# A change to a kernel

A Trainium2 kernel in Tile for eight cores. Each change is traced through the code before it is run; then its result is given, and at the end why.

## The inputs

From the reference program:

~~~python
kernel_name = 'mk_conv_seq_d2_conv_nchw96_r2_13c71b'
~~~

The reference program's inputs, by name, type and shape, before any split over the cores:

~~~text
x: bfloat16 [16, 48, 32, 32]
L0_conv_fc1_w: bfloat16 [48, 48]
L0_conv_fc1_b: bfloat16 [48]
L0_conv_fc1_s: bfloat16 [48]
L0_conv_fc1_t: bfloat16 [48]
L0_conv_ew: bfloat16 [96, 96]
L0_conv_eb: bfloat16 [96]
L0_conv_es: bfloat16 [96]
L0_conv_et: bfloat16 [96]
L0_conv_fc2_w: bfloat16 [48, 96]
L0_conv_fc2_b: bfloat16 [48]
L0_conv_fc2_s: bfloat16 [48]
L0_conv_fc2_t: bfloat16 [48]
L1_conv_w_f: bfloat16 [192, 96, 3, 3]
L1_conv_b_f: bfloat16 [192]
L1_conv_w_b: bfloat16 [192, 96, 3, 3]
L1_conv_b_b: bfloat16 [192]
L1_conv_w_proj: bfloat16 [48, 96]
L1_conv_gamma: bfloat16 [48]
L1_conv_beta: bfloat16 [48]
~~~

## The kernel

This version passes the check below. Lines that stand in the diff are not repeated here, as marked.

~~~python
import numpy as np
from concourse import mybir
import concourse.bass as bass
F32 = mybir.dt.float32
BF = mybir.dt.bfloat16
U32 = mybir.dt.uint32
U16 = mybir.dt.uint16
AF = mybir.ActivationFunctionType
OP = mybir.AluOpType
AX = mybir.AxisListType
def input_shard_spec():
    return {"x": (("core_a", "core_b", "hbm"), None, None, None)}
def _consts():
    p = np.arange(128)
    eye = np.eye(128, dtype=np.float32)
    off = {}
    cols = []
    n = 0
    def put(name, a):
        nonlocal n
        off[name] = (n, n + a.shape[1])
        cols.append(a.astype(np.float32))
        n += a.shape[1]
    put("I", eye)
    put("IH", 0.5 * eye)
    put("IQ", 0.25 * eye)
    put("ONE", np.ones((128, 128)))
    i2 = (p[:, None] % 64 == np.arange(64)[None]).astype(np.float32)
    put("NEG", -64.0 * i2)
    put("I2", i2)
    put("BO", -0.5 * (p[:, None] // 64 == p[None] // 64))
    put("MK", np.repeat((p[:, None] % 8 == np.arange(8)[None]).astype(np.float32), 64, axis=1))
    sel = np.zeros((128, 8, 128), np.float32)
    for q in range(128):
        sel[q, (q % 64) // 8, (q // 64) * 64:(q // 64) * 64 + 64] = 1
    nA = n
    put("SEL", sel.reshape(128, 1024))
    r = np.zeros((128, 2, 128), np.float32)
    r[np.arange(48), 0, np.arange(48)] = 1
    r[np.arange(48), 1, 64 + np.arange(48)] = 1
    put("R", r.reshape(128, 256))
    cb = np.concatenate(cols, 1)
    import ml_dtypes
    cb = cb.astype(ml_dtypes.bfloat16)
    cmb = ((p[:, None] % 64 == p[None] % 64) & (p[:, None] % 64 < 48)) / 16.0
    cf = np.concatenate([eye, (p % 64)[:, None], cmb], 1).astype(np.float32)
    return cb, off, cf, nA
def kernel(tc, ins, outs):
    nc = tc.nc
    out = outs[0][:, :, :, :]
    pe, act, dve, pool, sp = nc.tensor, nc.scalar, nc.vector, nc.gpsimd, nc.sync
    ET = mybir.EngineType
    cbn, off, cfn, nA = _consts()
    cbd = nc.inline_tensor(cbn, "kcb")
    cfd = nc.inline_tensor(cfn, "kcf")
    idd = [nc.dram_tensor("idx_scratch%d" % i, (2, 4096), BF) for i in range(2)]
# ... lines 57 to 68 stand in the diff
        sp.dma_start(out=x2[0:48].rearrange("c b h w -> c b (h w)"), in_=xs)
        act.dma_start(out=x2[48:96].rearrange("c b h w -> c b (h w)"), in_=xs)
        cb = cp.tile([128, cbn.shape[1]], BF, name="cb")
        fw = cp.tile([48, 48], BF, name="fw")
        cf = cp.tile([128, cfn.shape[1]], F32, name="cf")
        prm = {}
        late = []
        def pcol(name, key, rows, n):
            t_ = cp.tile([128, 1], BF, name="prm_" + name)
            prm[name] = t_
            if len(rows) == 2:
                dve.memset(t_[:], 0.0)
            for r0 in rows:
                sp.dma_start(out=t_[r0:r0 + n], in_=ins[key].unsqueeze(1))
        x1 = cp.tile([128, 32, 2, 34], BF, name="x1")
        hs = cp.tile([128, 32, 2, 34], BF, name="hs")
        WX = cp.tile([128, 3, 4, 128], BF, name="WX")
        WH = cp.tile([128, 3, 4, 128], BF, name="WH")
        BT = cp.tile([128, 2, 8, 128], BF, name="BT")
        WcT = cp.tile([98, 3, 128], BF, name="WcT")
        xw = cp.tile([98, 2, 8, 2, 64], BF, name="xw")
        F = cp.tile([96, 2, 128], BF, name="F")
        PJ = cp.tile([128, 2, 128], BF, name="PJ")
        xn = cp.tile([128, 2, 8, 48], F32, name="xn")
        ysb = cp.tile([128, 2, 16, 32], BF, name="ysb")
        xg = cp.tile([128, 2, 16, 32], BF, name="xg")
        dm = cp.tile([128, 512], BF, name="dm")
        wpj = cp.tile([48, 128], BF, name="wpj")
# ... lines 97 to 102 stand in the diff
        pcol("ft", "L0_conv_fc1_t", (0,), 48)
        sp.dma_start(out=cb[:, 0:nA], in_=cbd[:, 0:nA])
        sp.dma_start(out=cf[:], in_=cfd[:])
        ewt = cp.tile([96, 96], BF, name="ewt")
        sp.dma_start(out=ewt[:], in_=ins["L0_conv_ew"])
        pcol("es", "L0_conv_es", (0,), 96)
        pcol("eb", "L0_conv_eb", (0,), 96)
        pcol("et", "L0_conv_et", (0,), 96)
        wraw = cp.tile([128, 4 * 864], BF, name="wraw")
        for d, k in enumerate(("L1_conv_w_f", "L1_conv_w_b")):
            src = ins[k].rearrange("(g o) i a b -> o g (i a b)", g=4)
            dst = wraw[:].rearrange("p (g f) -> p g f", g=4)
            sp.dma_start(out=dst[64 * d:64 * d + 48], in_=src)
        sp.dma_start(out=cb[:, nA:], in_=cbd[:, nA:])
        f2w = cp.tile([48, 96], BF, name="f2w")
        sp.dma_start(out=f2w[:], in_=ins["L0_conv_fc2_w"])
        pcol("s2", "L0_conv_fc2_s", (0, 64), 48)
        pcol("b2", "L0_conv_fc2_b", (0, 64), 48)
        pcol("t2", "L0_conv_fc2_t", (0, 64), 48)
# ... lines 122 to 127 stand in the diff
        def P(name, n=128):
            return prm[name][0:n]
        I = C("I")
        IF = cf[:, 0:128]
        jcol = cf[:, 128:129]
        CMB = cf[:, 129:257]
        warm = pw_pool.tile([128, 512], F32, name="warm")
        def dummy(k=1, n=208):
            for _ in range(k):
                pe.matmul(warm[:, 0:n], lhsT=dm[:, 0:128], rhs=dm[:, 0:n], start=True, stop=True)
        whl = cp.tile([96, 3, 98], BF, name="whl")
        Cc = wp.tile([112, 64], F32, name="Cc")
        dve.memset(whl[:, 1, 96:98], 0.0)
# ... lines 141 to 148 stand in the diff
        pool.memset(F[:].rearrange("p a b -> p (a b)").bitcast(U32), 0)
        pool.memset(x1[32:64].rearrange("p a b c -> p (a b c)").bitcast(U32), 0x3F003F00)
        pool.memset(PJ[:].rearrange("p a b -> p (a b)").bitcast(U32), 0)
        pool.memset(ysb[96:128].rearrange("p a b c -> p (a b c)").bitcast(U32), 0)
        def pads(t_):
            v_ = t_[:].rearrange("p s b w -> p (s b) w")
            pool.memset(v_[0:128, :, 0:34:33], 0.0)
        dummy(k=18)
        x2v = x2[:].rearrange("c b (wr r) (wc k) -> c b wr r wc k", wr=4, wc=4)
        WR = [(0, 3), (1, 2)]
        def xwcopy(hf, w, fn):
            for b in range(2):
                o_ = xw[0:96, hf, 4 * b:4 * b + 4, w, :].rearrange("p q (r k) -> p r q k", r=8)
                fn(o_, x2v[:, b, WR[hf][w]])
        xwcopy(0, 0, dve.tensor_copy)
        xwcopy(0, 1, act.copy)
        xwcopy(1, 0, pool.tensor_copy)
        xwcopy(1, 1, pool.tensor_copy)
        pads(x1)
        pads(hs)
        weffb = cp.tile([48, 49], F32, name="weffb")
        dve.tensor_scalar(weffb[:, 0:48], fw[:], P("fs", 48), None, OP.mult)
        dve.tensor_scalar(weffb[:, 48:49], P("fb", 48), P("fs", 48), P("ft", 48), OP.mult, OP.add)
        whm = cp.tile([48, 98], BF, name="whm")
        dve.tensor_copy(whm[:, 0:48], weffb[:, 0:48])
        dve.tensor_copy(whm[:, 96:97], weffb[:, 48:49])
        dve.tensor_tensor(whm[:, 48:96], weffb[:, 0:48], whm[:, 0:48], OP.subtract)
        dve.tensor_tensor(whm[:, 97:98], weffb[:, 48:49], whm[:, 96:97], OP.subtract)
        pw = ps("pw")
        pe.matmul(pw[0:98, 0:48], lhsT=whm[:], rhs=I[0:48, 0:48], start=True, stop=True)
        W1T = cp.tile([98, 48], BF, name="W1T")
        act.copy(W1T[:], pw[0:98, 0:48])
        def pair_ap(hf, p, k=98):
            return xw[0:k, hf, p].rearrange("p w n -> p (w n)")
        ss = cp.tile([128, 2, 8], F32, name="ss")
# ... lines 184 to 191 stand in the diff
            for p in range(8):
                pe.matmul(ndv[:, p], lhsT=pair_ap(hf, p), rhs=W1T[:], start=(p == 0), stop=True, skip_group_check=True)
            sq = wp.tile([128, 384], F32, name="sq")
# ... lines 195 to 201 stand in the diff
            dve.tensor_scalar(sqv[:, hf], ss[:, hf], 1e24, 1.0, OP.mult, OP.min)
            act.activation(mx[:, hf], mx[:, hf], AF.Sqrt)
            Dq = wp.tile([128, 8, 64], BF, name="Dq")
# ... lines 205 to 268 stand in the diff
        for j in (0, 2):
            pool.tensor_copy(whl[:, j, 96:97], bA[:])
            pool.tensor_tensor(whl[:, j, 97:98], bA[:], whl[:, j, 96:97], OP.subtract)
        ibs, v8s, i8s = [], [], []
        OH1 = cp.tile([128, 8, 512], BF, name="OH1")
        idxB = cp.tile([128, 2, 8, 512], BF, name="idxB")
        Ds = [None, None]
        idxTs = [None, None]
        for hf in range(2):
            v8s.append(cp.tile([128, 8, 8], F32, name="v8_%d" % hf))
# ... lines 279 to 291 stand in the diff
            idxT = wp.tile([128, 64], BF, name="idxT")
            act.copy(idxT[:], pi[:, 0:64])
            sp.dma_start(out=idd[hf][:, :].rearrange("w (q n) -> (w q) n", n=64), in_=idxT[:])
            idxTs[hf] = idxT
        def idx_bcast(hf, p0, p1):
            for w in range(2):
                srcd = idd[hf][w:w + 1, 512 * p0:512 * p1].to_broadcast([64, 512 * (p1 - p0)])
                sp.dma_start(out=idxB[64 * w:64 * w + 64, hf, p0:p1].rearrange("p a b -> p (a b)"), in_=srcd)
        def make_D(hf):
            D = wp.tile([128, 8, 64], BF, name="D")
            dve.tensor_tensor(D[:], idxTs[hf][:].unsqueeze(1).to_broadcast([128, 8, 64]),
                              C("MK").rearrange("p (a b) -> p a b", a=8), OP.mult)
            Ds[hf] = D
        pf = [None]
# ... lines 306 to 312 stand in the diff
        be2 = cp.tile([112, 1], F32, name="be2")
        def proj_weights():
            pj = ps("pj")
            pe.matmul(pj[:, 0:48], lhsT=wpj[:], rhs=C("IH")[0:48, 0:48], start=True, stop=True)
            act.copy(PJ[0:48, 0, 0:48], pj[0:48, 0:48])
            act.copy(PJ[64:112, 0, 64:112], pj[64:112, 0:48])
            act.copy(PJ[0:48, 1, 64:112], pj[0:48, 0:48])
# ... lines 320 to 326 stand in the diff
                for d in range(2):
                    r = slice(64 * d, 64 * d + 48)
                    src = wraw[r, o0:o0 + 432].rearrange("p (i k) -> p i k", k=9)[:, :, 3 + kw]
                    pe.matmul(pl[r, g * 48:g * 48 + 48], lhsT=src, rhs=C(sc)[r, 64 * d:64 * d + 48], start=True, stop=True)
            plv = pl[:, 0:192].rearrange("p (g o) -> p g o", g=4)
            act.copy(Wd[0:48, kw, :, 0:48], plv[0:48])
# ... lines 333 to 345 stand in the diff
            def add(eng, cost, fn, *a):
                ops.append((eng, cost, fn, a))
            hm = wp.tile([96, 2, 8, 64], BF, name="hm")
# ... lines 349 to 368 stand in the diff
                if modes[p] == "P":
                    OH = wp.tile([128, 512], BF, name="OH", bufs=4)
                    dve.tensor_scalar(OH[:], st["pbc", p][:], jcol, None, OP.is_equal)
                elif modes[p] == "S":
                    OH = wp.tile([128, 512], BF, name="OH", bufs=4)
                    dve.tensor_scalar(OH[:], idxB[:, hf, p], jcol, None, OP.is_equal)
                else:
# ... lines 376 to 390 stand in the diff
                if p % 2 == 0 and w == 0:
                    st["gl", p // 2] = wp.tile([96, 2, 2, 512], BF, name="gl")
                act.activation(st["gl", p // 2][:, p % 2, w], st["pg", p, w][0:96, :], AF.Gelu)
            def tree(q, lvl):
                gl = st["gl", q][:].rearrange("p a b n -> p (a b) n")
                if lvl == 0:
                    t1 = st["t1"] = wp.tile([96, 4, 256], BF, name="t1")
                    dve.tensor_tensor(t1[:], gl[:, :, 0:256], gl[:, :, 256:512], OP.max)
                elif lvl == 1:
                    t1 = st["t1"]
                    t2 = st["t2"] = wp.tile([96, 4, 128], BF, name="t2")
                    dve.tensor_tensor(t2[:], t1[:, :, 0:128], t1[:, :, 128:256], OP.max)
                else:
                    t2 = st["t2"]
                    t3 = st["t2"][:].rearrange("p (a b) n -> p a b n", a=2)
                    dve.tensor_tensor(hm[:, :, 2 * q:2 * q + 2].rearrange("p w a n -> p a w n"),
                                      t3[:, :, :, 0:64], t3[:, :, :, 64:128], OP.max)
            def selfmax(w):
                dve.tensor_tensor(hm[:, w].rearrange("p q n -> p (q n)"), hm[:, w].rearrange("p q n -> p (q n)"), gs[:, w], OP.max)
            def fc2(sw):
                po = ps("po")
                for k in range(2):
                    w = k ^ sw
                    pe.matmul(po[:], lhsT=C("R")[0:48, 128 * k:128 * k + 128],
                              rhs=xw[0:48, hf, :, w], start=(k == 0), stop=False, skip_group_check=True)
                for k in range(2):
                    w = k ^ sw
                    pe.matmul(po[:], lhsT=F[:, k], rhs=hm[:, w].rearrange("p q n -> p (q n)"), start=False, stop=(k == 1), skip_group_check=True)
                st["po", sw] = po
            def fc2_ev(sw, k, b):
                wr = WR[hf][k ^ sw]
                rows = slice(64 * k, 64 * k + 48)
                src = st["po", sw][rows, 256 * b:256 * b + 256].rearrange("p (q r k) -> p r q k", q=4, r=8)
                if k == 0:
                    dst = x1[rows, 8 * wr:8 * wr + 8, b, 1:33]
                    dst = dst.rearrange("p r (q k) -> p r q k", q=4)
                    act.activation(dst, src, AF.Identity, bias=be2[rows])
                else:
                    s0 = 31 - 8 * wr
                    dst = x1[rows, s0 - 7:s0 + 1, b, 1:33][:, ::-1]
                    dst = dst.rearrange("p r (q k) -> p r q k", q=4)
                    dve.tensor_scalar(dst, src, be2[rows], None, OP.add)
            ev_cost = {0: 358, 1: 392}
            for q in range(2):
                add("pe", 0, bt_mm, q)
                add("act", 371, bt_ev, q)
            for w in range(2):
                add("pe", 0, self_mm, w)
                add("act", 478, self_ev, w)
            return locals()
        def run(ops):
            for eng, cost, fn, a in ops:
                fn(*a)
# ... lines 444 to 483 stand in the diff
        idx_bcast(1, 0, 4)
        idx_bcast(1, 4, 8)
        H["fc2"](0)
# ... lines 487 to 498 stand in the diff
            q1.append((eng, cost, H1[name], a))
# ... lines 500 to 516 stand in the diff
            add1("dve", 335, "selfmax", w)
        add1("pe", 0, "fc2", 0)
        for b in range(2):
            for k in range(2):
                add1(("act", "dve")[k], (358, 392)[k], "fc2_ev", 0, k, b)
        n8 = len(q1)
        add1("pe", 0, "fc2", 1)
        for b in range(2):
            for k in range(2):
                add1(("act", "dve")[k], (358, 392)[k], "fc2_ev", 1, k, b)
        H0["fc2"](1)
        for p in range(8):
            H1["oh_ev"](p)
        done = [0]
        def fill(ba, bd):
            a = d = 0
            while done[0] < len(q1):
                eng, cost, fn, ar = q1[done[0]]
                if eng == "act":
                    if a + cost > ba:
                        return
                    a += cost
                elif eng == "dve":
                    if d + cost > bd:
                        return
                    d += cost
                fn(*ar)
                done[0] += 1
        st6 = cp.tile([112, 4, 6], F32, name="st6")
        yp = None
# ... lines 547 to 560 stand in the diff
            if s % 4 == 0:
                yp = ps("yp")
            yv = yp[:, 64 * (s % 4):64 * (s % 4) + 64].rearrange("p (b w) -> p b w", b=2)
            pe.matmul(yv, lhsT=PJ[0:112, 0], rhs=hs[0:112, t, :, 1:33], start=True, stop=False, skip_group_check=True)
            pe.matmul(yv, lhsT=PJ[0:112, 1], rhs=hs[0:112, 31 - t, :, 1:33], start=False, stop=True, skip_group_check=True)
        def yevac(t):
            s = t - 16
            act.copy(ysb[0:112, :, s - 3:s + 1, :].rearrange("p b s w -> p s b w"),
                     yp[0:112, 0:256].rearrange("p (s b w) -> p s b w", s=4, b=2))
            dve.bn_stats(st6[:, s // 4], yp[0:112, 0:256])
        xpart(0, 0)
        xpart(0, 1)
        for t in range(32):
            if t == 8:
                while done[0] < n8:
# ... lines 576 to 586 stand in the diff
                xpart(u, t % 2)
# ... lines 588 to 603 stand in the diff
            th = wp.tile([112, 64], F32, name="th")
            act.activation(th[:], Cc[:], AF.Tanh, scale=0.5)
            dve.scalar_tensor_tensor(hs[0:112, t, :, 1:33], og[:].rearrange(BW, b=2), 1.0, th[:].rearrange(BW, b=2), OP.add, OP.mult)
            fill(760, 700)
            if t > 16 and t % 4 == 0:
                yevac(t - 1)
            if t == 2:
                proj_weights()
            if t == 12:
                pool.memset(xg[32:64].rearrange("p b s w -> p (b s w)").bitcast(U32), 0)
                pool.memset(xg[96:128].rearrange("p b s w -> p (b s w)").bitcast(U32), 0)
                for b in range(2):
                    pool.tensor_copy(xg[0:112, b], x1[0:112, 16:32, b, 1:33])
        proj(31)
        yevac(31)
        mv = cp.tile([112, 2], F32, name="mv")
        dve.bn_aggr(mv[:], st6[:])
        msq = cp.tile([112, 1], F32, name="msq")
        dve.tensor_tensor(msq[:], mv[:, 0:1], mv[:, 0:1], OP.mult)
        dve.tensor_copy(snd[0:112, 0:1], mv[:, 0:1])
        dve.tensor_tensor(snd[0:112, 1:2], mv[:, 1:2], msq[:], OP.add)
        ally = cp.tile([128, 8, 1024], BF, name="ally")
        allx = cp.tile([128, 8, 1024], BF, name="allx")
        alls = cp.tile([128, 8, 2], F32, name="alls")
        with tc.collective(replica_groups=[list(range(8))], shared_outs=[ally[:], allx[:], alls[:]], sems=3) as cc:
            inc0 = cc.remote_dma_broadcast_einops(allx[:], xg[:].rearrange("p b s w -> p (b s w)"), remote_sem=cc.sems[0], repeat="R p f -> S p R f")
            inc1 = cc.remote_dma_broadcast_einops(ally[:], ysb[:].rearrange("p b s w -> p (b s w)"), remote_sem=cc.sems[1], repeat="R p f -> S p R f")
            inc2 = cc.remote_dma_broadcast_einops(alls[:], snd[:], remote_sem=cc.sems[2], repeat="R p f -> S p R f")
            cc.wait_inc(cc.sems[0], 16, acquire=[allx[:]])
            cc.wait_inc(cc.sems[1], 16, acquire=[ally[:]])
            cc.wait_inc(cc.sems[2], 16, acquire=[alls[:]])
        ssum = cp.tile([128, 2], F32, name="ssum")
        dve.tensor_reduce(ssum[:], alls[:].rearrange("p r f -> p f r"), AX.X, OP.add)
        pst = ps("pst")
        pe.matmul(pst[:, 0:2], lhsT=CMB, rhs=ssum[:], start=True, stop=True)
        gst = cp.tile([128, 2], F32, name="gst")
        dve.tensor_copy(gst[:], pst[:, 0:2])
        va = cp.tile([128, 4], F32, name="va")
        dve.tensor_tensor(va[:, 0:1], gst[:, 0:1], gst[:, 0:1], OP.mult)
        dve.tensor_tensor(va[:, 1:2], gst[:, 1:2], va[:, 0:1], OP.subtract)
        dve.tensor_scalar(va[:, 1:2], va[:, 1:2], 1e-5, None, OP.add)
        pool.tensor_tensor(va[:, 2:3], va[:, 1:2], mh[:], OP.pow)
        sb = cp.tile([128, 2], F32, name="sb")
        dve.tensor_tensor(sb[:, 0:1], va[:, 2:3], P("ga"), OP.mult)
        dve.tensor_tensor(va[:, 3:4], sb[:, 0:1], gst[:, 0:1], OP.mult)
        dve.tensor_tensor(sb[:, 1:2], P("be"), va[:, 3:4], OP.subtract)
        ov = out.rearrange("(r b) c h w -> c r b (h w)", r=8)
        for r in range(8):
            yr = wp.tile([112, 1024], BF, name="yr")
            act.activation(yr[:], ally[0:112, r], AF.Relu, scale=sb[0:112, 0:1], bias=sb[0:112, 1:2])
            fr = wp.tile([112, 2, 16, 32], BF, name="fr")
            dve.tensor_tensor(fr[0:48].rearrange("p b s w -> p (b s w)"), yr[0:48], allx[0:48, r], OP.add)
            for b in range(2):
                a0 = yr[64:112, 512 * b:512 * b + 512].rearrange("p (s w) -> p s w", s=16)
                a1 = allx[64:112, r, 512 * b:512 * b + 512].rearrange("p (s w) -> p s w", s=16)
                dve.tensor_tensor(fr[64:112, b][:, ::-1], a0, a1, OP.add)
            sp.dma_start(out=ov[:, r, :, 512:1024], in_=fr[0:48].rearrange("p b s w -> p b (s w)"))
            sp.dma_start(out=ov[:, r, :, 0:512], in_=fr[64:112].rearrange("p b s w -> p b (s w)"))
~~~

## The check

Each version is built for the chip and then run in the instruction-level simulator with its race detector on. The run must end, and the outputs must be finite and agree with the reference within bounds. A version can fail by a data race, a semaphore race, a deadlock, NaN or inf, wrong values, a read of memory that it has not written, or a refusal by the build. The simulator fills memory that was never written with NaN and refuses most reads of bytes that still belong to an earlier tile. Tile gives a tile its slot at its first write; tiles of one tag take their slots in the order in which the code first writes them, while other ready work may be reordered; a deadlock over slots is found when the kernel is built. The race detector takes semaphore waits and drains, with what follows from them, as order. Queue order serves between TensorE's matmuls and transposes, except in the row-tile case below; on another engine it does not order a compute instruction's write after an earlier compute instruction's read, whatever the distance. It also counts as data races, when nothing orders them, two engines on one PSUM bank and 32-partition quadrant, reads included; two matmuls from different row tiles of one tiling mode into one bank and quadrant; and two Pool instructions in which different Q7 cores both read or both write the same 16 partitions, the cores being counted from each operand's start partition. A wait on an engine's compute instruction covers its earlier compute instructions. Most reads of SBUF or PSUM bytes last written under another tensor's name are refused, padding included.

## Change 1, to the kernel above

~~~diff
--- before.py
+++ after.py
@@ -57,12 +57,17 @@
     ins = {k: v[tuple(slice(None) for _ in v.shape)] for k, v in ins.items()}
     x = ins["x"]
     with tc.tile_pool(name="c", bufs=1) as cp, tc.tile_pool(name="w", bufs=2) as wp, \
-            tc.tile_pool(name="z", bufs=2, space=bass.MemoryType.PSUM) as zp, \
+            tc.tile_pool(name="za", bufs=2, space=bass.MemoryType.PSUM) as zap, \
+            tc.tile_pool(name="zb", bufs=2, space=bass.MemoryType.PSUM) as zbp, \
             tc.tile_pool(name="pw", bufs=1, space=bass.MemoryType.PSUM) as pw_pool, \
-            tc.tile_pool(name="ps", bufs=5, space=bass.MemoryType.PSUM) as pp, \
+            tc.tile_pool(name="ps", bufs=3, space=bass.MemoryType.PSUM) as pp, \
             tc.manual_schedule(engines={ET.PE, ET.Activation, ET.DVE, ET.Pool, ET.SP}):
         def ps(name):
             return pp.tile([128, 512], F32, name=name, tag="w")
+        def psa(name):
+            return zap.tile([128, 512], F32, name=name, tag="za")
+        def psb(name):
+            return zbp.tile([128, 512], F32, name=name, tag="zb")
         act.preload_act_table_set("sqrt_and_others")
         x2 = cp.tile([96, 2, 32, 32], BF, name="x2")
         xs = x.rearrange("b c h w -> c b (h w)")
@@ -97,6 +102,8 @@
         snd = cp.tile([128, 2], F32, name="snd")
         mh = cp.tile([128, 1], F32, name="mh")
         dve.memset(dm[:], 0.0)
+        dve.memset(WX[:], 0.0)
+        dve.memset(WH[:], 0.0)
         sp.dma_start(out=fw[:], in_=ins["L0_conv_fc1_w"])
         pcol("fs", "L0_conv_fc1_s", (0,), 48)
         pcol("fb", "L0_conv_fc1_b", (0,), 48)
@@ -122,6 +129,12 @@
         dve.memset(wpj[:], 0.0)
         sp.dma_start(out=wpj[:].rearrange("o (d c) -> o d c", d=2)[:, :, 0:48],
                      in_=ins["L1_conv_w_proj"].rearrange("o (d c) -> o d c", d=2))
+        for d, k in enumerate(("L1_conv_b_f", "L1_conv_b_b")):
+            bsrc = ins[k].rearrange("(u g o) -> u g o", u=1, g=4)
+            sp.dma_start(out=WX[48:49, 1, :, 64 * d:64 * d + 48], in_=bsrc)
+            sp.dma_start(out=WX[49:50, 1, 2, 64 * d:64 * d + 48], in_=bsrc[:, 2])
+        pcol("ga", "L1_conv_gamma", (0, 64), 48)
+        pcol("be", "L1_conv_beta", (0, 64), 48)
         def C(name, rows=slice(None)):
             a, b = off[name]
             return cb[rows, a:b]
@@ -141,8 +154,6 @@
         dve.memset(Cc[:], 0.0)
         dve.memset(snd[:], 0.0)
         dve.memset(mh[:], -0.5)
-        dve.memset(WX[:], 0.0)
-        dve.memset(WH[:], 0.0)
         pool.memset(xw[96:98].rearrange("p a b c d -> p (a b c d)").bitcast(U32), 0x3F803F80)
         pool.memset(WcT[:, :, 96:128], 0.0)
         pool.memset(BT[:, :, :, 96:128], 0.0)
@@ -184,8 +195,7 @@
         mx = cp.tile([128, 2, 8], F32, name="mx")
         rn = cp.tile([128, 2, 8], F32, name="rn")
         sqv = cp.tile([128, 2, 8], F32, name="sqv")
-        nods, sqs, Dqs, xnTs, Gs = [], [], [], [], []
-        dummy(k=3)
+        nods, sqs, Dqs, xnTs, Gs = [], [], [], [], [[], []]
         for hf in range(2):
             nd = ps("nd")
             ndv = nd[:, 0:384].rearrange("p (q c) -> p q c", q=8)
@@ -195,7 +205,6 @@
             act.activation(sq[:], nd[:, 0:384], AF.Square)
             nods.append(ndv)
             sqs.append(sq)
-            dummy(k=4)
         def norms(hf):
             dve.tensor_reduce(ss[:, hf], sqs[hf][:].rearrange("p (q c) -> p q c", q=8), AX.X, OP.add)
             dve.tensor_scalar(mx[:, hf], ss[:, hf], 1e-24, None, OP.max)
@@ -205,64 +214,66 @@
             pool.tensor_tensor(Dq[:], C("I2").unsqueeze(1).to_broadcast([128, 8, 64]),
                                sqv[:, hf].unsqueeze(2).to_broadcast([128, 8, 64]), OP.mult)
             Dqs.append(Dq)
-        norms(0)
         def normalize(hf):
             dve.reciprocal(rn[:, hf], mx[:, hf])
             for j in range(2):
                 q = slice(4 * j, 4 * j + 4)
                 dve.tensor_tensor(xn[:, hf, q], nods[hf][:, q], rn[:, hf, q].unsqueeze(2).to_broadcast([128, 4, 48]), OP.mult)
         def transp(hf):
-            pt = ps("pt")
-            ptv = pt[:].rearrange("p (q n) -> p q n", q=8)
-            xnT = wp.tile([128, 8, 64], F32, name="xnT")
+            xnT = [[wp.tile([128, 4, 64], F32, name="xnT%d%d" % (j, w)) for w in range(2)] for j in range(2)]
             for j in range(2):
-                for p in range(4 * j, 4 * j + 4):
+                pts = [(psa, psb)[j]("pt") for w in range(2)]
+                for p in range(4):
                     for w in range(2):
                         r = slice(64 * w, 64 * w + 64)
-                        pe.matmul(ptv[64 * w:64 * w + 48, p], lhsT=xn[r, hf, p, :], rhs=IF[r, r], start=True, stop=True)
+                        ptv = pts[w][:, 0:256].rearrange("p (q n) -> p q n", q=4)
+                        pe.matmul(ptv[64 * w:64 * w + 48, p], lhsT=xn[r, hf, 4 * j + p, :], rhs=IF[r, r], start=True, stop=True)
                 for w in range(2):
                     r = slice(64 * w, 64 * w + 48)
-                    q = slice(4 * j, 4 * j + 4)
-                    (act.copy if w == 0 or hf == 1 else dve.tensor_copy)(xnT[r, q], ptv[r, q])
+                    (act.copy if w == 0 or hf == 1 else dve.tensor_copy)(
+                        xnT[j][w][r], pts[w][r, 0:256].rearrange("p (q n) -> p q n", q=4))
             xnTs.append(xnT)
-        def gram_pre(hf):
-            G = zp.tile([128, 512], F32, name="G", tag="z")
-            Gv = G[:].rearrange("p (q m) -> p q m", q=8)
-            pe.matmul(Gv, lhsT=I, rhs=C("NEG").unsqueeze(1).to_broadcast([128, 8, 64]), start=True, stop=False, skip_group_check=True)
-            Gs.append(Gv)
-        def gram(hf):
-            Gv = Gs[hf]
-            pe.matmul(Gv, lhsT=C("BO"), rhs=Dqs[hf][:], start=False, stop=False, skip_group_check=True)
-            for p in range(8):
+        def gram_pre(hf, j):
+            G = (ps, psb)[hf]("G")
+            Gv = G[:, 0:256].rearrange("p (q m) -> p q m", q=4)
+            pe.matmul(Gv, lhsT=I, rhs=C("NEG").unsqueeze(1).to_broadcast([128, 4, 64]), start=True, stop=False, skip_group_check=True)
+            Gs[hf].append(Gv)
+        def gram_dq(hf, j):
+            pe.matmul(Gs[hf][j], lhsT=C("BO"), rhs=Dqs[hf][:, 4 * j:4 * j + 4], start=False, stop=False, skip_group_check=True)
+        def gram(hf, j):
+            for p in range(4):
                 for w in range(2):
-                    a = xnTs[hf][64 * w:64 * w + 48, p]
-                    pe.matmul(Gv[64 * w:64 * w + 64, p], lhsT=a, rhs=a, start=False, stop=True, skip_group_check=True)
+                    a = xnTs[hf][j][w][64 * w:64 * w + 48, p]
+                    pe.matmul(Gs[hf][j][64 * w:64 * w + 64, p], lhsT=a, rhs=a, start=False, stop=True, skip_group_check=True)
         esb = cp.tile([96, 1], F32, name="esb")
-        pe1 = warm[:, 208:512]
+        pe1 = ps("pe1")
         eT = cp.tile([48, 3, 96], F32, name="eT")
         wc = cp.tile([96, 3, 49], F32, name="wc")
         bA = cp.tile([96, 1], F32, name="bA")
-        normalize(0)
         for j in range(2):
             pe.matmul(pe1[0:48, j * 96:j * 96 + 96], lhsT=ewt[:, 48 * j:48 * j + 48], rhs=I[0:96, 0:96], start=True, stop=True)
+        dummy(k=3)
+        norms(0)
         act.copy(eT[:, 2], pe1[0:48, 0:96])
         act.copy(eT[:, 1], pe1[0:48, 96:192])
         pool.tensor_tensor(eT[:, 0], eT[:, 2], eT[:, 1], OP.subtract)
         esf = cp.tile([96, 1], F32, name="esf")
         pool.tensor_copy(esf[:], P("es", 96))
         pool.tensor_scalar(esb[:], P("eb", 96), P("es", 96), P("et", 96), OP.mult, OP.add)
-        gram_pre(0)
-        dummy(k=6)
+        normalize(0)
         norms(1)
         transp(0)
-        pe2 = warm[:, 208:512]
+        pe2 = ps("pe2")
         for j in range(3):
             pe.matmul(pe2[0:96, 49 * j:49 * j + 49], lhsT=eT[:, j], rhs=weffb[:], start=True, stop=True)
         act.activation(wc[:].rearrange("p a b -> p (a b)"), pe2[0:96, 0:147], AF.Identity, scale=esf[:])
         act.preload_act_table_set("gelu_and_others")
-        dummy(k=2)
+        for j in range(2):
+            gram_pre(0, j)
+            gram_dq(0, j)
         normalize(1)
-        gram(0)
+        for j in range(2):
+            gram(0, j)
         pool.tensor_copy(whl[:, :, 0:48], wc[:, :, 0:48])
         pool.tensor_tensor(whl[:, :, 48:96], wc[:, :, 0:48], whl[:, :, 0:48], OP.subtract)
         pool.tensor_tensor(bA[:], wc[:, 2, 48:49], esb[:], OP.add)
@@ -279,13 +290,13 @@
             i8s.append(cp.tile([128, 8, 8], U32, name="i8_%d" % hf))
         def topk(hf, p, lag=1):
             if p < 8:
-                dve.max(v8s[hf][:, p], Gs[hf][:, p])
+                dve.max(v8s[hf][:, p], Gs[hf][p // 4][:, p % 4])
             if p >= lag:
-                dve.max_index(i8s[hf][:, p - lag], v8s[hf][:, p - lag], Gs[hf][:, p - lag])
+                dve.max_index(i8s[hf][:, p - lag], v8s[hf][:, p - lag], Gs[hf][(p - lag) // 4][:, (p - lag) % 4])
         def indices(hf):
             ib = wp.tile([128, 64], BF, name="ib")
             dve.tensor_copy(ib[:], i8s[hf][:].rearrange("p a b -> p (a b)"))
-            pi = ps("pi")
+            pi = psa("pi")
             for w in range(2):
                 r = slice(64 * w, 64 * w + 64)
                 pe.matmul(pi[r, 0:64], lhsT=ib[r, :], rhs=I[r, r], start=True, stop=True)
@@ -306,7 +317,7 @@
         def fc2_weights():
             f2s = cp.tile([48, 96], BF, name="f2s")
             pool.tensor_scalar(f2s[:], f2w[:], P("s2", 48), None, OP.mult)
-            pf = ps("pf")
+            pf = psa("pf")
             pe.matmul(pf[0:96, 0:48], lhsT=f2s[:], rhs=I[0:48, 0:48], start=True, stop=True)
             act.copy(F[:, 0, 0:48], pf[0:96, 0:48])
             act.copy(F[:, 1, 64:112], pf[0:96, 0:48])
@@ -320,7 +331,7 @@
             act.copy(PJ[64:112, 1, 0:48], pj[64:112, 0:48])
         def lstm_weights(xh, kw):
             Wd = (WX, WH)[xh]
-            pl = warm[:, 208:512]
+            pl = psa("pl")
             for g in range(4):
                 o0 = g * 864 + xh * 432
                 sc = ("IH" if g != 2 else "I") if xh == 0 else ("IQ" if g != 2 else "IH")
@@ -333,13 +344,11 @@
             act.copy(Wd[64:112, kw, :, 64:112], plv[64:112])
         for p in range(10):
             topk(0, p, 2)
-        transp(1)
-        gram_pre(1)
-        gram(1)
-        pe3 = warm[:, 208:512]
+        pe3 = psa("pe3")
         for j in range(3):
             pe.matmul(pe3[0:98, 96 * j:96 * j + 96], lhsT=whl[:, j], rhs=I[0:96, 0:96], start=True, stop=True)
         act.copy(WcT[:, :, 0:96], pe3[0:98, 0:288].rearrange("p (a b) -> p a b", a=3))
+        transp(1)
         def half_ops(hf, modes):
             ops = []
             st = {}
@@ -349,20 +358,20 @@
             gs = wp.tile([96, 2, 512], BF, name="gs")
             bts = {}
             def bt_mm(q):
-                pb = ps("pbt")
+                pb = (psa, ps)[hf]("pbt")
                 for p in range(4):
                     pe.matmul(pb[:, p * 96:p * 96 + 96], lhsT=pair_ap(hf, 4 * q + p, 96), rhs=WcT[0:96, 1, 0:96], start=True, stop=True)
                 bts[q] = pb
             def bt_ev(q):
                 act.copy(BT[:, hf, 4 * q:4 * q + 4, 0:96], bts[q][:, 0:384].rearrange("p (a b) -> p a b", a=4))
             def self_mm(w):
-                pself = ps("pself")
+                pself = (psa, ps)[hf]("pself")
                 pe.matmul(pself[:].rearrange("p (q n) -> p q n", q=8), lhsT=WcT[:, 2], rhs=xw[:, hf, :, w], start=True, stop=True)
                 st["self", w] = pself
             def self_ev(w):
                 act.activation(gs[:, w], st["self", w][0:96, :], AF.Gelu)
             def oh_mm(p):
-                pb = ps("pbc")
+                pb = psa("pbc")
                 pe.matmul(pb[:], lhsT=C("SEL")[:, 128 * p:128 * p + 128], rhs=Ds[hf][:].rearrange("p a b -> p (a b)"), start=True, stop=True)
                 st["pbc", p] = pb
             def oh_ev(p):
@@ -376,15 +385,15 @@
                     OH = OH1[:, p]
                     pool.tensor_scalar(OH, idxB[:, hf, p], jcol, None, OP.is_equal)
                 st["OH", p] = OH
-            def a_mm(p):
-                for w in range(2):
+            def a_mm(p, w):
+                if p < 8:
                     pg = ps("pg")
                     pe.matmul(pg[:].rearrange("p (k n) -> p k n", k=8), lhsT=WcT[:, 0],
                               rhs=xw[:, hf, p, w].unsqueeze(1).to_broadcast([98, 8, 64]),
                               start=True, stop=False, skip_group_check=True)
                     st["pg", p, w] = pg
-            def g_mm(p):
-                for w in range(2):
+            def g_mm(p, w):
+                if p < 8:
                     r = slice(64 * w, 64 * w + 64)
                     pe.matmul(st["pg", p, w][:], lhsT=BT[r, hf, p], rhs=st["OH", p][r, :], start=False, stop=True, skip_group_check=True)
             def gelu(p, w):
@@ -444,40 +453,49 @@
         H0 = half_ops(0, "PPPPSSSS")
         run(H0["ops"])
         H = H0
-        dummy(k=4)
         indices(0)
         idx_bcast(0, 4, 8)
         make_D(0)
-        dummy(k=6)
-        H["a_mm"](0)
+        dummy(k=3)
+        for j in range(2):
+            gram_pre(1, j)
+            gram_dq(1, j)
+        H["a_mm"](0, 0)
         for p in (0, 1):
             H["oh_mm"](p)
+        H["a_mm"](0, 1)
         H["oh_ev"](0)
         H["oh_ev"](1)
-        H["g_mm"](0)
-        H["a_mm"](1)
+        H["g_mm"](0, 0)
+        H["g_mm"](0, 1)
+        H["a_mm"](1, 0)
         for p in range(8):
             if p + 2 < 4:
                 H["oh_mm"](p + 2)
             H["gelu"](p, 0)
+            H["g_mm"](p + 1, 0)
+            H["a_mm"](p + 1, 1)
             H["gelu"](p, 1)
-            if p + 1 < 8:
-                H["g_mm"](p + 1)
+            H["g_mm"](p + 1, 1)
+            if p < 2:
+                gram(1, p)
             dummy(k=2)
             if p + 2 < 8:
                 H["oh_ev"](p + 2)
-                H["a_mm"](p + 2)
-            topk(1, p)
-            if 0 <= p < 6:
-                lstm_weights(p // 3, p % 3)
-            if p == 6:
+                H["a_mm"](p + 2, 0)
+            if p >= 2:
+                topk(1, p - 2)
+            if 1 <= p < 7:
+                lstm_weights((p - 1) // 3, (p - 1) % 3)
+            if p == 7:
                 fc2_weights()
             if p % 2 == 1:
                 for l in range(3):
                     H["tree"](p // 2, l)
             if p == 6:
                 dve.tensor_scalar(be2[:], P("b2", 112), P("s2", 112), P("t2", 112), OP.mult, OP.add)
-        topk(1, 8)
+        for p in range(6, 9):
+            topk(1, p)
         for w in range(2):
             H["selfmax"](w)
         indices(1)
@@ -487,12 +505,6 @@
         for b in range(2):
             for k in range(2):
                 H["fc2_ev"](0, k, b)
-        for d, k in enumerate(("L1_conv_b_f", "L1_conv_b_b")):
-            bsrc = ins[k].rearrange("(u g o) -> u g o", u=1, g=4)
-            sp.dma_start(out=WX[48:49, 1, :, 64 * d:64 * d + 48], in_=bsrc)
-            sp.dma_start(out=WX[49:50, 1, 2, 64 * d:64 * d + 48], in_=bsrc[:, 2])
-        pcol("ga", "L1_conv_gamma", (0, 64), 48)
-        pcol("be", "L1_conv_beta", (0, 64), 48)
         H1 = half_ops(1, "GGGGGGGG")
         q1 = list(H1["ops"])
         def add1(eng, cost, name, *a):
@@ -500,17 +512,21 @@
         for k in range(2):
             for b in range(2):
                 q1.append((("act", "dve")[k], (358, 392)[k], H0["fc2_ev"], (1, k, b)))
+        add1("pe", 0, "a_mm", 0, 0)
+        add1("pe", 0, "a_mm", 0, 1)
+        add1("pe", 0, "g_mm", 0, 0)
+        add1("pe", 0, "g_mm", 0, 1)
+        add1("pe", 0, "a_mm", 1, 0)
         for p in range(8):
-            add1("pe", 0, "a_mm", p)
-            add1("pe", 0, "g_mm", p)
-            if p >= 1:
-                add1("act", 478, "gelu", p - 1, 0)
-                add1("act", 478, "gelu", p - 1, 1)
+            add1("act", 478, "gelu", p, 0)
+            add1("pe", 0, "g_mm", p + 1, 0)
+            add1("pe", 0, "a_mm", p + 1, 1)
+            add1("act", 478, "gelu", p, 1)
+            add1("pe", 0, "g_mm", p + 1, 1)
+            add1("pe", 0, "a_mm", p + 2, 0)
             if p % 2 == 0 and p >= 2:
                 for l in range(3):
                     add1("dve", (602, 335, 202)[l], "tree", p // 2 - 1, l)
-        add1("act", 478, "gelu", 7, 0)
-        add1("act", 478, "gelu", 7, 1)
         for l in range(3):
             add1("dve", (602, 335, 202)[l], "tree", 3, l)
         for w in range(2):
@@ -547,14 +563,23 @@
         BW = "p (b w) -> p b w"
         GORD = "figo"
         GW = {"i": 0, "f": 1, "g": 2, "o": 3}
-        zs = {}
+        za = {}
+        zb = {}
         def xpart(u, part):
             if part == 0:
-                zs[u] = zp.tile([128, 2, 4, 64], F32, name="z", tag="z")
-            for gi in (2 * part, 2 * part + 1):
+                za[u] = zap.tile([128, 2, 3, 64], F32, name="za", tag="za")
+            elif u % 4 == 0:
+                zb[u // 4] = zbp.tile([128, 8, 64], F32, name="zb", tag="zb")
+            for gi in ((0, 1), (2, 3))[part]:
+                if gi < 3:
+                    o_ = za[u][:, :, gi]
+                    st_ = gi == 0
+                else:
+                    o_ = zb[u // 4][:, 2 * (u % 4):2 * (u % 4) + 2]
+                    st_ = u % 4 == 0
                 for kw in (1, 0, 2):
-                    pe.matmul(zs[u][:, :, gi].rearrange("p s (b w) -> p s b w", b=2), lhsT=WX[0:112, kw, GW[GORD[gi]]],
-                              rhs=x1[0:112, 2 * u:2 * u + 2, :, kw:kw + 32], start=(kw == 1 and gi == 0), stop=False, skip_group_check=True)
+                    pe.matmul(o_.rearrange("p s (b w) -> p s b w", b=2), lhsT=WX[0:112, kw, GW[GORD[gi]]],
+                              rhs=x1[0:112, 2 * u:2 * u + 2, :, kw:kw + 32], start=(kw == 1 and st_), stop=False, skip_group_check=True)
         def proj(t):
             nonlocal yp
             s = t - 16
@@ -576,11 +601,12 @@
                     fill(1e9, 1e9)
                 xpart(4, 0)
                 xpart(4, 1)
-            z = zs[t // 2][:, t % 2]
+            z = za[t // 2][:, t % 2]
+            zo = zb[t // 8][:, t % 8]
             if t > 0:
                 for gi in range(4):
                     for kw in range(3):
-                        pe.matmul(z[:, gi].rearrange(BW, b=2), lhsT=WH[0:112, kw, GW[GORD[gi]]], rhs=hs[0:112, t - 1, :, kw:kw + 32],
+                        pe.matmul((z[:, gi] if gi < 3 else zo).rearrange(BW, b=2), lhsT=WH[0:112, kw, GW[GORD[gi]]], rhs=hs[0:112, t - 1, :, kw:kw + 32],
                                   start=False, stop=(kw == 2), skip_group_check=True)
             u = t // 2 + 1
             if u < 16 and u != 4:
@@ -588,16 +614,14 @@
             if t > 16:
                 proj(t - 1)
             dummy(k=5 if t >= 8 else 3)
-            tf = wp.tile([112, 64], F32, name="tf")
-            tig = wp.tile([112, 2, 64], F32, name="tig")
+            fig = wp.tile([112, 3, 64], F32, name="fig")
             og = wp.tile([112, 64], F32, name="og")
-            act.activation(tf[:], z[0:112, 0], AF.Tanh)
-            act.activation(tig[:], z[0:112, 1:3], AF.Tanh)
-            act.activation(og[:], z[0:112, 3], AF.Tanh)
+            act.activation(fig[:], z[0:112], AF.Tanh)
+            act.activation(og[:], zo[0:112], AF.Tanh)
             vv = wp.tile([112, 64], F32, name="vv")
             uu = wp.tile([112, 64], F32, name="uu")
-            dve.scalar_tensor_tensor(vv[:], tf[:], 1.0, Cc[:], OP.add, OP.mult)
-            dve.scalar_tensor_tensor(uu[:], tig[:, 0], 1.0, tig[:, 1], OP.add, OP.mult)
+            dve.scalar_tensor_tensor(vv[:], fig[:, 0], 1.0, Cc[:], OP.add, OP.mult)
+            dve.scalar_tensor_tensor(uu[:], fig[:, 1], 1.0, fig[:, 2], OP.add, OP.mult)
             Cc = wp.tile([112, 64], F32, name="Cc")
             dve.scalar_tensor_tensor(Cc[:], vv[:], 0.5, uu[:], OP.mult, OP.add)
             fill(480, 400)
~~~

### Trace

**1. Hunks in order.**
- PSUM pools: `z` (2) and `ps` (5) become `za` (2), `zb` (2) and `ps` (3); `pw` stays 1. New helpers `psa` and `psb`.
- The memsets of `WX` and `WH` move up; the bias DMAs and `pcol("ga")`/`pcol("be")` move up.
- Dummies move or go; `norms(0)` and `normalize(0)` move.
- `transp` uses one PSUM tile per (j, w), and `xnT` becomes four tiles.
- Gram is split into two half tiles per `hf`: `ps` for hf 0, `psb` for hf 1. `gram_dq` is separate.
- `pe1` and `pe2` go to `ps`; `pe3`, `pi`, `pf`, `pl`, `pbc` go to `psa`; `pbt` and `pself` go to `psa` for hf 0 and `ps` for hf 1.
- `a_mm` and `g_mm` work per w. The half-0 loop and the `q1` list are reordered.
- LSTM: `za` holds f, i, g; `zb` holds o for eight steps; `tf` and `tig` become `fig`.

**2. Space.** Banks: 2+2+1+3 = 8, the Trainium skill's PSUM count. `zb` `[128, 8, 64]` is 512 fp32, exactly one 2 KiB bank; `za` is 384 columns. In SBUF, `xnT` goes from 2 KiB × 2 to 4 tags × 1 KiB × 2, growth 4 KiB; `fig` equals `tf` plus `tig`. The growth is small.

Could the four `xnT` tiles share one tag? `pcol` makes many live `t_` tiles in a `bufs=1` pool that differ only by `name`, so the name sets the tag. Closed.

**3. Moved writes.** `dve.memset(WX[:], 0.0)` now precedes the DMAs into `WX[48:49, 1, ...]` and `WX[49:50, 1, 2, ...]`. Does anything erase these rows later? The old memsets are removed, and the printed weight copies write `Wd[0:48, ...]` and `Wd[64:112, ...]`. Rows 48 and 49 survive. `pcol`, `prm` and `ins` exist before the new place. The tracked write-after-write makes the DMA wait for the memset.

**4. Early `ps` slots (3).** Does any first write wait for a release that stands later on a blocked queue? `pw`, `nd0`, `nd1` fill three. `pe1` takes `pw`'s slot after `act.copy(W1T...)`. `pe2` comes after `normalize(0)` and after the `eT` copies, so two slots are due. At `gram_pre(0, j)` only `nd1` is held past this point; `pe2` is read by the `wc` activation, earlier in the code. Both G tiles therefore get slots. Even if one took `nd1`'s slot, `normalize(1)` depends on no later PE work. Closed.

**5. Early `za` and `zb`.** `transp(0)`: two `psa` tiles for j=0, two `psb` tiles for j=1, all copied out inside. `pe3` is copied out before `transp(1)`. `gram_pre(1, j)` takes both `zb` slots after `transp(1)` has emptied them, and holds them until `topk(1, 8)`. No `psb` call falls between. `zb[0]` of the LSTM is first written after that.

The `psa` tiles of half 0: `pbc` 0 and 1 are live; `oh_mm(2)` needs `oh_ev(0)`, earlier. At p=1, `oh_mm(3)` needs `oh_ev(1)`, and `pl` needs `oh_ev(2)` from p=0. Closed.

**6. Gram values and banks.** `gram_pre` has `start=True` and clears its own bank; `gram_dq` and `gram` accumulate. Row groups 0 and 64 write partitions 0:64 and 64:128 of G, different quadrants. `transp` now gives each w a bank. Only rows written (`64*w` to `64*w + 48`) are read. `topk(1, p - 2)` starts at p=2, after `gram(1, 0)` and `gram(1, 1)`. It covers 0..5, then 6, 7, 8; index 8 does only `max_index` on 7, at `Gs[1][1][:, 3]`. Complete.

**7. Half-0 loop.** Slots: pg(0,0), pg(0,1), pg(1,0) are all three. At p=0, `gelu(0,0)` frees one for `a_mm(1,1)`, and `gelu(0,1)` frees one for `a_mm(2,0)`. `g_mm(1,·)` uses `OH` 1, made before the loop; `oh_ev(p + 2)` at p serves `g_mm` at p+1. At p=6: `a_mm(7,1)` and `g_mm(7,·)`, no new `a_mm`. At p=7 index 8 is a no-op by `if p < 8`. Three slots suffice, every release being earlier in the code.

**8. Fill with `pj`.** Could `proj_weights` at t=2 find all three slots held by pg tiles whose gelu comes later? Before the loop, half 0's second `po` holds one.
- t=0: fill(480) does `bt_ev(0)`; fill(760) does `bt_ev(1)`.
- t=1: `self_ev(0)`, then `self_ev(1)`.
- t=2: `fc2_ev(1,0,0)`; then `fc2_ev(1,0,1)` and `fc2_ev(1,1,0)`. The next, 784 > 700, returns.

So at `pj` only `po` is held and no pg exists. A slot is free.

Would a strict rotation matter? Under it the old five slots would give `pj` the slot of the still-held `po` (po, bt, bt, self, self, pj). Slots come from the free pool. Closed.

**9. Later fill.** t=3 writes pg(0,0), pg(0,1), pg(1,0), then `gelu(0,0)`, then a_mm(1,1). Each fill advances one gelu. At t=8, `fill(1e9, 1e9)` empties the list, so `po` is gone before `yp` at t=17. `gl` has two buffers: `gelu(4,0)` needs tree(0), listed at p=2; `gelu(6,0)` needs tree(1), listed at p=4. The last trees 2 and 3 follow. `a_mm` 8 and 9 are no-ops.

**10. LSTM flags and indices.** For `za`, gate 0 with kw=1 clears the bank; gates 1 and 2 overwrite on clear bits. For `zb`, only `u % 4 == 0` starts, in a fresh tile; u=1..3 find their columns clear. M=128 clears all quadrants. Column `2*(u%4)+t%2` equals `t % 8`: t=0 → 0, t=13 (u=6) → 5, t=31 → 7. `fig` holds f, i, g, so `vv` uses f and `uu` uses (i+1)·g as before.

Slots: `za[2]` at t=2 follows `za[0]`'s read at t=1; `za[4]` and `za[5]` at t=8 follow reads at 5 and 7. `zb[2]` at t=15 follows `zb[0]`'s last read at t=7.

**11. New bank sharing.** At odd t, `xpart(u, 1)` writes `zb` in the bank `og` reads at the same t, for example t=1: PE writes columns 2–3 while ACT reads column 1. Is it a collision? The Trainium skill's PSUM page counts disjoint columns of one bank and quadrant as colliding. Both accesses are to one tile, and Tile's bank tracking serializes two engines on one bank within a tensor, so the read waits for the `xpart` writes. The next PE write to that bank is the recurrence at t+1, which needs `hs[t]`, hence `og`. Ordered both ways. The old kernel's `ptv` had the same pattern, with PE writing j=1 while j=0 was copied. Closed.

**12. Weighing.** No slot cycle, lost write or bad index was found. The riskiest new access is the `og` read of the eight-step `zb` bank beside `xpart`; it closes by same-tensor bank tracking and by `rhs=hs[0:112, t - 1, :, kw:kw + 32]`. Next is the three-slot `ps` pool, closed by the count at t=2. The forecast is a pass.

Verdict before the run: it passes the check (chance of passing: 83 in 100).

### Result

The version passed the check.

## Why change 1 passed

A near version deadlocked:

~~~text
concourse.bass_interp.DeadlockException: Deadlock detected!
Tile pg_524 (needed by I-525, InstMatmult from kernel.py::391) is waiting for a slot of tag 'w' of pool 'ps' (bufs=3); all of that tag's slots are held by pg_500, pg_502, pg_522.
If the tiles on a line above must be live at the same time, raise bufs= for their tag or give some of them another tag.
Core 0, ins I-527, InstMatmult from kernel.py::341 deadlocked waiting for instruction I-525, InstMatmult from kernel.py::391 to start in instruction I-527
Core 0, ins I-528, InstMatmult from kernel.py::341 deadlocked waiting for instruction I-527, InstMatmult from kernel.py::341 to start in instruction I-528
[cut]
~~~

From that version to this one (the hunks that bear on the fault; 2 others are left out):

~~~diff
--- before.py
+++ after.py
@@ -386,6 +386,6 @@
                     pool.tensor_scalar(OH, idxB[:, hf, p], jcol, None, OP.is_equal)
                 st["OH", p] = OH
-            def a_mm(p):
-                for w in range(2):
+            def a_mm(p, w):
+                if p < 8:
                     pg = ps("pg")
                     pe.matmul(pg[:].rearrange("p (k n) -> p k n", k=8), lhsT=WcT[:, 0],
@@ -461,18 +461,21 @@
             gram_pre(1, j)
             gram_dq(1, j)
-        H["a_mm"](0)
+        H["a_mm"](0, 0)
         for p in (0, 1):
             H["oh_mm"](p)
+        H["a_mm"](0, 1)
         H["oh_ev"](0)
         H["oh_ev"](1)
-        H["g_mm"](0)
-        H["a_mm"](1)
+        H["g_mm"](0, 0)
+        H["g_mm"](0, 1)
+        H["a_mm"](1, 0)
         for p in range(8):
             if p + 2 < 4:
                 H["oh_mm"](p + 2)
             H["gelu"](p, 0)
+            H["g_mm"](p + 1, 0)
+            H["a_mm"](p + 1, 1)
             H["gelu"](p, 1)
-            if p + 1 < 8:
-                H["g_mm"](p + 1)
+            H["g_mm"](p + 1, 1)
             if p < 2:
                 gram(1, p)
@@ -480,5 +483,5 @@
             if p + 2 < 8:
                 H["oh_ev"](p + 2)
-                H["a_mm"](p + 2)
+                H["a_mm"](p + 2, 0)
             if p >= 2:
                 topk(1, p - 2)
~~~

The easiest place to break was the three-slot tag `w` of pool `ps` in the half-0 loop. A `pg` tile is freed only by its gelu on ACT, and both the PE and ACT streams run in order.

In the near version `a_mm(p + 2)` wrote both w tiles late in trip p, before `lstm_weights`. The ids in the message fit p=1, though the pairing is inferred. `pg_500` and `pg_502` are then the tiles of index 2, and `pg_522` and `pg_524` those of index 3. The instructions and tiles of trip 1 in between fill 504 to 521 exactly. Three tiles hold the slots, and I-525 waits for `gelu(2, 0)`.

On ACT that gelu stands behind the `act.copy` calls of `lstm_weights`, first called at p=1. Those copies need the `pl` matmuls I-527 and I-528, which stand behind I-525 on PE. That is the cycle.

The passing version writes only `H["a_mm"](p + 2, 0)` there. It places `H["a_mm"](p + 1, 1)` after `H["gelu"](p, 0)`. Before `lstm_weights` at p=1 the live tiles are (2,0), (2,1) and (3,0): three, with every needed release earlier in the code. The rule comes from the message and the code: a PE write must not need a slot whose release waits behind ACT work that needs later PE work.

On a chip. No chip run of this version is shown, and a pass in the simulator leaves that open.

The trace in hindsight. The forecast was right. Step 7 decided it: "every release being earlier in the code" holds for each `pg` write in the half-0 loop. It did not name the `lstm_weights` copies on ACT that make a later release fatal. Step 12 closes the `ps` pool "by the count at t=2"; that count covers `pj`, while the loop is closed by step 7. Step 11 is too broad in "At odd t, `xpart(u, 1)` writes `zb` in the bank `og` reads": at t=7 and t=31 the `xpart` call is skipped, and at t=15 and t=23 it writes `zb[2]` and `zb[3]` while `og` reads `zb[1]` and `zb[2]`. Its closing argument stands. The fill costs of step 8 recount correctly. In step 9 "Each fill advances one gelu" is false: at t=6 `fill(480, 400)` runs only `tree(0, 1)`, since 335 + 202 = 537 > 400, and advances no gelu; no slot count turns on it. Step 5 is loose in that both G tiles are held until `topk(1, 8)`: the first is last read by `topk(1, 4)`, which does no harm. The pass settles the slot and bank doubts for the check only.

To carry over. When a PSUM pool is cut to fewer slots, count live tiles at each write. If the next write needs a release that comes later in the code, check whether the releasing engine has earlier work queued that needs matmuls behind the blocked write.
